# A change to a kernel

A Trainium2 kernel in raw Bass. Each change is traced through the code before it is run; then its result is given, and at the end why.

## The reference

~~~python
import numpy as np
import jax
import jax.numpy as jnp
def _softmax(x, axis=-1):
    return jax.nn.softmax(x, axis=axis)
def _gelu(x):
    return jax.nn.gelu(x, approximate=True)
def _silu(x):
    return jax.nn.silu(x)
def _sigmoid(x):
    return jax.nn.sigmoid(x)
def _layernorm(x, axis=-1, eps=1e-05):
    m = jnp.mean(x, axis=axis, keepdims=True)
    v = jnp.var(x, axis=axis, keepdims=True)
    return (x - m) / jnp.sqrt(v + eps)
def _scatter_add(tgt, idx, src, axis=0):
    return tgt.at[idx].add(src)
def _segment_sum(src, seg, n):
    return jax.ops.segment_sum(src, seg, n)
kernel_name = 'mk_gnn_ffn_d1_gnn_r8_256db6'
def setup_inputs(seed: int=0):
    np.random.seed(seed)
    _w = jnp.asarray
    def _rec_inputs():
        import jax
        import jax.numpy as jnp
        _gk = jax.random.key(seed)
        x = -8.776e-05 + 1 * jax.random.normal(jax.random.fold_in(_gk, 1), (2500, 256), jnp.float32)
        src = jax.random.randint(jax.random.fold_in(_gk, 2), (80000,), 0, 2500, jnp.int32)
        dst = jax.random.randint(jax.random.fold_in(_gk, 3), (80000,), 0, 2500, jnp.int32)
        _o = jnp.argsort(dst, stable=True)
        src = src[_o]
        dst = dst[_o]
        return (x, src, dst)
    x, src, dst = _rec_inputs()
    def _L0_gnn_setup():
        import jax, jax.numpy as jnp
        import numpy as np
        N = 2500
        E = 80000
        F_IN = 256
        H = 4
        F_OUT = 64
        NEG_SLOPE = 0.2
        key = jax.random.key(seed)
        k = jax.random.split(key, 6)
        x = jax.random.normal(k[0], (N, F_IN), jnp.float32)
        edge_src = jax.random.randint(k[1], (E,), 0, N, jnp.int32)
        edge_dst = jax.random.randint(k[2], (E,), 0, N, jnp.int32)
        W = jax.random.normal(k[3], (H, F_IN, F_OUT), jnp.float32) * (1.0 / np.sqrt(F_IN))
        a_src = jax.random.normal(k[4], (H, F_OUT), jnp.float32) * 0.1
        a_dst = jax.random.normal(k[5], (H, F_OUT), jnp.float32) * 0.1
        return {'x': x, 'edge_src': edge_src, 'edge_dst': edge_dst, 'W': W, 'a_src': a_src, 'a_dst': a_dst}
    _L0_gnn_all = _L0_gnn_setup()
    _L0_gnn_in = {k: v for k, v in _L0_gnn_all.items() if k in ('W', 'a_src', 'a_dst')}
    del _L0_gnn_all
    def _L0_ffn_setup():
        import jax, jax.numpy as jnp
        import numpy as np
        E = 8
        K = 2
        D = 256
        H = 512
        DOUT = 256
        EPS = 1e-05
        key = jax.random.key(seed)
        ks = jax.random.split(key, 9)
        s = 0.02
        return {'x': jax.random.normal(ks[0], (4, 1024, D), jnp.float32), 'gamma': 1.0 + 0.05 * jax.random.normal(ks[1], (D,), jnp.float32), 'beta': 0.05 * jax.random.normal(ks[2], (D,), jnp.float32), 'Wr': 0.01 * jax.random.normal(ks[3], (D, E), jnp.float32), 'br': jnp.zeros((E,), jnp.float32), 'W1': s * jax.random.normal(ks[4], (E, D, H), jnp.float32), 'b1': s * jax.random.normal(ks[5], (E, H), jnp.float32), 'W2': s * jax.random.normal(ks[6], (E, H, DOUT), jnp.float32), 'b2': s * jax.random.normal(ks[7], (E, DOUT), jnp.float32)}
    _L0_ffn_all = _L0_ffn_setup()
    _L0_ffn_in = {k: v for k, v in _L0_ffn_all.items() if k in ('gamma', 'beta', 'Wr', 'br', 'W1', 'b1', 'W2', 'b2')}
    del _L0_ffn_all
    return {'x': x, 'src': src, 'dst': dst, 'L0_gnn_W': _L0_gnn_in['W'], 'L0_gnn_a_src': _L0_gnn_in['a_src'], 'L0_gnn_a_dst': _L0_gnn_in['a_dst'], 'L0_ffn_gamma': _L0_ffn_in['gamma'], 'L0_ffn_beta': _L0_ffn_in['beta'], 'L0_ffn_Wr': _L0_ffn_in['Wr'], 'L0_ffn_br': _L0_ffn_in['br'], 'L0_ffn_W1': _L0_ffn_in['W1'], 'L0_ffn_b1': _L0_ffn_in['b1'], 'L0_ffn_W2': _L0_ffn_in['W2'], 'L0_ffn_b2': _L0_ffn_in['b2']}
def reference(x, src, dst, L0_gnn_W, L0_gnn_a_src, L0_gnn_a_dst, L0_ffn_gamma, L0_ffn_beta, L0_ffn_Wr, L0_ffn_br, L0_ffn_W1, L0_ffn_b1, L0_ffn_W2, L0_ffn_b2):
    import jax
    import jax.numpy as jnp
    def _L0_gnn_ref(x, edge_src, edge_dst, W, a_src, a_dst):
        import jax, jax.numpy as jnp
        import numpy as np
        N = 2500
        E = 80000
        F_IN = 256
        H = 4
        F_OUT = 64
        NEG_SLOPE = 0.2
        h = jnp.einsum('nf,hfo->nho', x, W)
        e_s = jnp.einsum('nho,ho->nh', h, a_src)
        e_d = jnp.einsum('nho,ho->nh', h, a_dst)
        scores = jax.nn.leaky_relu(e_s[edge_src] + e_d[edge_dst], NEG_SLOPE)
        m = jax.ops.segment_max(scores, edge_dst, num_segments=N)
        m = jnp.where(jnp.isfinite(m), m, 0.0)
        ex = jnp.exp(scores - m[edge_dst])
        denom = jax.ops.segment_sum(ex, edge_dst, num_segments=N)
        alpha = ex / jnp.maximum(denom[edge_dst], 1e-09)
        msg = alpha[:, :, None] * h[edge_src]
        agg = jax.ops.segment_sum(msg, edge_dst, num_segments=N)
        return jax.nn.relu(agg).reshape(N, H * F_OUT)
    def _L0_ffn_ref(x, gamma, beta, Wr, br, W1, b1, W2, b2):
        import jax, jax.numpy as jnp
        import numpy as np
        E = 8
        K = 2
        D = 256
        H = 512
        DOUT = 256
        EPS = 1e-05
        mu = jnp.mean(x, axis=-1, keepdims=True)
        var = jnp.mean(jnp.square(x - mu), axis=-1, keepdims=True)
        xn = (x - mu) * jax.lax.rsqrt(var + EPS) * gamma + beta
        logits = jnp.einsum('bsd,de->bse', xn, Wr) + br
        top_vals, top_idx = jax.lax.top_k(logits, K)
        w = jax.nn.softmax(top_vals, axis=-1)
        w_full = jnp.einsum('bsk,bske->bse', w, jax.nn.one_hot(top_idx, E, dtype=w.dtype))
        y = jnp.zeros(x.shape[:-1] + (DOUT,), x.dtype)
        for e in range(E):
            h = jax.nn.gelu(jnp.einsum('bsd,dh->bsh', xn, W1[e]) + b1[e], approximate=False)
            y_e = jnp.einsum('bsh,hd->bsd', h, W2[e]) + b2[e]
            y = y + y_e * w_full[..., e, None]
        return y
    x = x + _L0_gnn_ref(_layernorm(x, axis=-1), src, dst, L0_gnn_W, L0_gnn_a_src, L0_gnn_a_dst)
    x = x + _L0_ffn_ref(_layernorm(x, axis=-1)[None], L0_ffn_gamma, L0_ffn_beta, L0_ffn_Wr, L0_ffn_br, L0_ffn_W1, L0_ffn_b1, L0_ffn_W2, L0_ffn_b2)[0]
    return x
_drawn_inputs = setup_inputs
def setup_inputs(seed=0):
    import zlib
    import numpy as np
    out = dict(_drawn_inputs(seed))
    spreads = {'L0_ffn_br': (0.0, 0.1)}
    factors = {'L0_ffn_gamma': 5.929, 'L0_ffn_beta': 4.756, 'L0_ffn_b1': 8.0, 'L0_ffn_b2': 4.279}
    for name, (base, spread) in spreads.items():
        noise = np.random.default_rng([zlib.crc32(name.encode()), seed]).standard_normal(out[name].shape)
        drawn = base * np.exp(spread * noise) if base else spread * noise
        out[name] = jnp.asarray(drawn.astype(out[name].dtype))
    for name, factor in factors.items():
        out[name] = (out[name] * factor).astype(out[name].dtype)
    return out
~~~

## The kernel

This version passes the check below. Parts that the changes do not touch are left out, as marked.

~~~python
import concourse.bass as bass
from concourse import mybir
from contextlib import ExitStack
class Chain:
    def __init__(self, eng, sem):
        self.eng, self.sem, self.done, self.trip, self.per_trip, self.base = eng, sem, 0, 0, 0, 0
    def link(self, ins):
        self.done += 1
        ins.then_inc(self.sem, 1)
        self.eng.wait_ge(self.sem, self.done + self.trip * self.per_trip)
    def enter(self, trip, per_trip):
        self.trip, self.per_trip, self.base = trip, per_trip, self.done
    def leave(self, trips):
        assert self.done - self.base == self.per_trip, (self.done - self.base, self.per_trip)
        self.done = self.base + trips * self.per_trip
        self.trip, self.per_trip = 0, 0
def gat_moe_kernel(nc, x, src, dst, gnn_w, a_src, a_dst, gamma, beta, wr, br, w1, b1, w2, b2, out):
    fp32, bf16, i32 = mybir.dt.float32, mybir.dt.bfloat16, mybir.dt.int32
    ALU = mybir.AluOpType
    ACT = mybir.ActivationFunctionType
    AX = mybir.AxisListType
    P = 128
    N, F = x.shape
    H, _, FO = gnn_w.shape
    HF = H * FO
    KF = F // P
    E = src.shape[0]
    TPR = 5
    RL = TPR * P
    Q = E // RL
    assert Q * RL == E and Q <= P
    NB = (N + P - 1) // P
    LASTB = N - (NB - 1) * P
    CHUNKS = E // P
    G = (CHUNKS + 2 * NB - 1) // 2
    NT = 2 * G
    PH = 32
    NPH = (NT + PH - 1) // PH
    TG = (NPH * PH + P - 1) // P
    TABT = TG * P
    RING = 128
    AHEAD = 80
    SUB = P // PH
    KINDS = 3
    BT = 8
    GB = BT // 2
    NBAT = NT // BT
    PB = PH // BT
    assert NT % BT == 0 and CHUNKS * P == E and RING % PH == 0 and H * PH == P
    MW = HF + H
    NE, _, HID = w1.shape
    FC = HID // P
    BS = P
    TOP = 2
    NBLK = (TOP * N + NE * (BS - 1)) // BS
    EG = (N + BS - 1) // BS
    BIG = 1e38
    EPS = 1e-5
    h_tab = nc.dram_tensor("h_tab", (NB * P, MW), fp32).ap()
    ed_tab = nc.dram_tensor("ed_tab", (TABT * P + NB * P, H), fp32).ap()
    ed_parts = ed_tab[0:TABT * P, :].rearrange("(t i r) h -> i t (r h)", i=SUB, r=PH)
    ds_tab = nc.dram_tensor("ds_tab", (CHUNKS, 2 * P), i32).ap()
    rs_tab = nc.dram_tensor("rs_tab", (TABT, P), fp32).ap()
    chain_tab = nc.dram_tensor("chain_tab", (2, 1 + TABT * SUB), fp32).ap()
    z_tab = nc.dram_tensor("z_tab", (NB * P, F), fp32).ap()
    ys_tab = nc.dram_tensor("ys_tab", (TOP * NB * P + NBLK * BS, F), fp32).ap()
    NH = NBLK
    dst_rows = dst.rearrange("(q j) -> q j", q=Q)
    dst_chunks = dst.rearrange("(c p) -> c p", p=P)
    src_chunks = src.rearrange("(c p) -> c p", p=P)
    ctx = ExitStack()
    with ctx:
        def sb(name, shape, dt=fp32):
            return ctx.enter_context(nc.sbuf_tensor(name, shape, dt))
        def sem(name):
            return ctx.enter_context(nc.semaphore(name))
        psum = ctx.enter_context(nc.psum_tensor("psum", [P, 8, 512], fp32))
        bank = [psum[:, i, :] for i in range(8)]
        ring = sb("ring", [P, RING, MW])
        ring_flat = ring[:, :, :].rearrange("p s w -> p (s w)")
        used = [0]
        def early(width, dt=fp32):
            a = ring_flat[:, used[0]:used[0] + width]
            used[0] += width
            return a if dt == fp32 else a.bitcast(dt)
        xs0 = early(NB * F).rearrange("p (b f) -> p b f", b=NB)
        xT0 = early(4 * F).rearrange("p (u b k n) -> p u b k n", u=2, b=2, k=KF)
        h_stage = early(4 * MW).rearrange("p (u b f) -> p u b f", u=2, b=2)
        wide = HF + 2 * H
        w_ext = early(KF * wide).rearrange("p (k w) -> p k w", k=KF)
        a_bc = early(2 * HF).rearrange("p (s f) -> p s f", s=2)
        w_tmp = early(2 * HF).rearrange("p (s f) -> p s f", s=2)
        q_tmp = early(NB * Q).rearrange("p (b q) -> p b q", b=NB)
        diag = early(Q)
        ends_i = early(1, i32)
        ends_f = early(1)
        drow = early(NB * RL, i32).rearrange("p (u j) -> p u j", u=NB)
# ... lines 98 to 114 left out
        qbi = early(1, i32)
        diagS = early(NB + 1)
        S_r, lo_c, hi_c, nt, T2, off = (early(NB + 1) for _ in range(6))
        S_i, lo_i, hi_i, nt_i = (early(NB + 1, i32) for _ in range(4))
        d_off, full = early(NB), early(NB)
        tile_id, blk_of, chunk, pad, d_sub, key = (early(TG) for _ in range(6))
        chunk_i = early(TG, i32)
        cmp_t = early(TG * NB).rearrange("p (g b) -> p g b", g=TG)
        cmp_o = early(TG * NB).rearrange("p (g b) -> p g b", g=TG)
        assert used[0] <= RING * MW, used
        srcP = sb("srcP", [P, NPH * PH], i32)
        Dcol = sb("Dcol", [P, NPH * PH])
        RS_all = sb("RS_all", [P, NPH, P + 1])
        exA_flat = RS_all[:, :, :].rearrange("p f e -> p (f e)")
        X, seeds = sb("X", [P, 2, P]), sb("seeds", [P, 2, P])
        runs = sb("runs", [P, KINDS, P])
        TB = sb("TB", [P, 2, P])
        edY, Fw, Z, Ex = (sb(n, [P, P]) for n in ("edY", "Fw", "Z", "Ex"))
        part_ends, ends_T, C, carries = (sb(n, [P, PH]) for n in ("part_ends", "ends_T", "C", "carries"))
        fac = sb("fac", [P, H])
        OHB = 4
        shared = sb("shared", [P, OHB * BT * P])
        dst_oh = shared[:, 0:OHB * BT * P].rearrange("p (u t d) -> p u t d", u=OHB, t=BT)
        rows = shared[0:1, 0:2 * TABT].rearrange("p (n t) -> p n t", n=2)
        acc = sb("acc", [P, NB, MW])
        acc_flat = acc[:, :, :].rearrange("p b w -> p (b w)")
        ident = sb("ident", [P, P])
        ones = sb("ones", [P, P])
        iota_f = sb("iota_f", [P, P])
        pcol = sb("pcol", [P, 1])
        spos = sb("spos", [P, NB], i32)
        e_node = sb("e_node", [P, NB, 2 * H])
        KH = KINDS * H
        at_links = [0]
        def link_row(width, rows_=PH):
            a = links[0:rows_, at_links[0]:at_links[0] + width]
            at_links[0] += width
            return a
        links = sb("links", [P, 2400])
        rs_part = link_row(NPH * PH, P).rearrange("p (f r) -> p f r", f=NPH)
        goes = [link_row(2 * P + 1) for _ in range(2)]
# ... lines 156 to 161 left out
        old, fm, fm1 = sb("old", [1, H]), sb("fm", [1, H]), sb("fm1", [1, H])
        oh_row = sb("oh_row", [1, P])
        edB_flat = sb("tail_consts", [P, 192])[:, :]
        wr_sb = edB_flat[:, 0:KF * NE].rearrange("p (k e) -> p k e", k=KF)
        at = KF * NE
        br_bc = edB_flat[:, at:at + NE]
        NCOL = NE * FC + 2 * KF
        col_rows = edB_flat[0:NCOL, at + NE:at + NE + P]
        col_T = edB_flat[:, at + NE + P:at + NE + P + NCOL]
        b1_T = col_T[:, 0:NE * FC]
        wr_g, wr_b = (edB_flat[:, at + NE + n * KF * NE:at + NE + (n + 1) * KF * NE]
                      .rearrange("p (k e) -> p k e", k=KF) for n in range(2))
        wr_sum, wr_off = (edB_flat[:, at + NE + 2 * KF * NE + n * NE:at + NE + 2 * KF * NE + (n + 1) * NE]
                          for n in range(2))
        assert (2 * KF + 2) * NE <= P
        gamma_col, beta_col = col_T[:, NE * FC:NE * FC + KF], col_T[:, NE * FC + KF:NCOL]
        at += NE + P + NCOL
        assert at <= 192
        b2_bc = links[:, 0:NE * F].rearrange("p (e f) -> p e f", e=NE)
        used[0] = 0
        late = early
        xn1 = late(NB * F).rearrange("p (b f) -> p b f", b=NB)
        st1 = late(NB * 6).rearrange("p (b s) -> p b s", s=6)
        mean1, rstd1, shift1, tmp1, tmp2, top1, top2, w_a, w_b, valid = (late(NB) for _ in range(10))
        rden = late(NB * H).rearrange("p (b h) -> p b h", h=H)
        xT1 = late(4 * F).rearrange("p (u k b n) -> p u k b n", u=2, b=2, k=KF)
        upper = late(P)
        lg, eq, oh_a, oh_b, mask, pos_e, rank, tot = (
            late(NB * NE).rearrange("p (b e) -> p b e", e=NE) for _ in range(8))
        incl = late(NE * NB).rearrange("p (e b) -> p e b", e=NE)
        carry_on = late(NE * NB).rearrange("p (e b) -> p e b", e=NE)
        e_less = late(NE)
        n_blk, n_incl, n_excl = late(NE), late(NE), late(NE)
        assert (NPH - 1) * PH % RING == 0 and used[0] <= PH * MW
        used[0] = PH * MW
        x_again_flat = late(NB * F)
        x_again = x_again_flat.rearrange("p (b f) -> p b f", b=NB)
        w1_all = late(NE * KF * HID).rearrange("p (e w) -> p e w", e=NE)
        FREED = (RING - PH) * MW
        assert used[0] <= FREED
        W2_FIRST = (FREED - used[0]) // (FC * F)
        w2_all = late(NE * FC * F).rearrange("p (e c f) -> p e c f", e=NE, c=FC)
        raw_off = late(NB * NE).rearrange("p (b e) -> p b e", e=NE)
        gran = late(EG)
        n_cmp = late(NE * EG).rearrange("p (e g) -> p e g", e=NE)
        blk_cmp = late(NBLK * (NE - 1)).rearrange("p (j e) -> p j e", j=NBLK)
        blk_f = late(NBLK)
        blk_e = late(NBLK, i32)[0:1, :]
        PAIRS = TOP * NB
        pos_i, lane_i, col_i = (late(PAIRS, i32) for _ in range(3))
        lane_f = late(PAIRS // 2, bf16)
        col_f, lane32 = late(PAIRS), late(PAIRS)
        pair_f = late(PAIRS)
        iota_b = late(P // 2, bf16)
        CH = 10
        assert PAIRS % CH == 0
        col_eq = late(2 * CH * NH // 2, bf16).rearrange("p (u i c) -> p u i c", u=2, i=CH)
        who_b, who_t, node_f, spare = late(NH), late(NH), late(NH), late(NH)
        node_ix, dest_ix = late(NH, i32), late(NH, i32)
        parts = [0]
        def over_x(width):
            a = x_again_flat[:, parts[0]:parts[0] + width]
            parts[0] += width
            assert parts[0] <= NB * F
            return a
        XB = 8
        YB = 4
        xs_in = over_x(XB * F).rearrange("p (u f) -> p u f", u=XB)
        xsT = over_x(2 * KF * BS).rearrange("p (u k n) -> p u k n", u=2, k=KF)
        h_rows = over_x(2 * HID).rearrange("p (u h) -> p u h", u=2)
        hT = exA_flat[:, 0:2 * FC * BS]\
            .rearrange("p (u c n) -> p u c n", u=2, c=FC)
        y_out = shared[:, 0:YB * F].rearrange("p (u f) -> p u f", u=YB)
        OUT_SET = 4
        yA = xn1
        yB = w1_all.rearrange("p e w -> p (e w)")[:, 0:NB * F].rearrange("p (b f) -> p b f", b=NB)
        lane_oh = shared[:, 0:PAIRS * P // 2].bitcast(bf16).rearrange("p (i n) -> p i n", i=PAIRS)
        col_oh = exA_flat[:, 0:PAIRS * NH].bitcast(bf16).rearrange("p (i s c) -> p i s c", i=PAIRS, s=2)
        assert used[0] <= RING * MW, used
        s_const, s_pool, s_dve = sem("s_const"), sem("s_pool"), sem("s_dve")
        x_in, w_in, a_in, ends_in = (sem(n) for n in ("x_in", "w_in", "a_in", "ends_in"))
        pads_set, bigs_set, ed_filled = sem("pads_set"), sem("bigs_set"), sem("ed_filled")
        row_diag, row_ends, q_ready = sem("row_diag"), sem("row_ends"), sem("q_ready")
        qb_ready, half_ready, counted, ds_put = (sem(n) for n in ("qb_ready", "half_ready", "counted", "ds_put"))
        brow_in, S_diag, S_done = sem("brow_in"), sem("S_diag"), sem("S_done")
        chunks_ready, lay_in = sem("chunks_ready"), sem("lay_in")
        lay_ready, lay_T, lay_copied = sem("lay_ready"), sem("lay_T"), sem("lay_copied")
        cols_T, row_made, rows_in = sem("cols_T"), sem("row_made"), sem("rows_in")
# ... lines 250 to 252 left out
        X_SETS = ((0, NB),)
        wext_ready = sem("wext_ready")
        xn_ready, xT_done, xT_copied, h_done, h_copied = (
            sem(n) for n in ("xn_ready", "xT_done", "xT_copied", "h_done", "h_copied"))
        h_stored = [sem(f"h_stored{u}") for u in range(2)]
        e_copied = sem("e_copied")
        start_ready, next_done, spos_ready = sem("start_ready"), sem("next_done"), sem("spos_ready")
# ... lines 260 to 265 left out
        gates_made, turned_w, fac_used, fac_in = (sem(n) for n in ("gates_made", "turned_w", "fac_used", "fac_in"))
        gathered = [sem(f"gathered{u}") for u in range(RING // PH)]
        gap_made, fac_made, oh_row_ready, b2_in = (
            sem(n) for n in ("gap_made", "fac_made", "oh_row_ready", "b2_in"))
# ... lines 270 to 275 left out
        NSUM = len(sums)
# ... lines 277 to 279 left out
        SETS = ((0, 4), (4, 12), (12, NB))
# ... lines 281 to 300 left out
        def numbers(engine, table, first, count, lo, hi):
            return nc.values_load_multi_w_load_instructions(
                table[0:1, first:first + count], engines=[engine], min_val=lo, max_val=hi,
                skip_runtime_bounds_check_because="counts of a path that is bounded by its construction")[1]
        NCONST = 9
        LAYOUT_AT = (6, 7, 8)
        @block.sync
        def _(sp):
            with nc.allow_non_contiguous_dma(reason="one element a row"):
                sp.dma_start(ends_i[0:Q, :], dst_rows[:, RL - 1:RL]).then_inc(ends_in, 16)
            ds_rows = ds_tab.rearrange("c (n p) -> c n p", n=2)
            for n, chunks in enumerate((dst_chunks, src_chunks)):
                sp.dma_start(ds_rows[:, n, :], chunks).then_inc(ds_put, 16)
            sp.wait_ge(pads_set, 1)
            full = (NB - 1) * P
            sp.dma_start(xs0[:, 0:NB - 1, :], x[0:full, :].rearrange("(b p) f -> p b f", p=P))\
              .then_inc(x_in, 16)
            sp.dma_start(xs0[0:LASTB, NB - 1, :], x[full:N, :]).then_inc(x_in, 16)
            for k in range(KF):
                sp.dma_start(w_ext[:, k, 0:HF].rearrange("p (h o) -> p h o", h=H),
                             gnn_w[:, k * P:(k + 1) * P, :].rearrange("h f o -> f h o"))\
                  .then_inc(w_in, 16)
            for s, a in enumerate((a_src, a_dst)):
                sp.dma_start(a_bc[:, s, :], a.rearrange("h o -> (h o)").partition_broadcast(P))\
                  .then_inc(a_in, 16)
            sp.wait_ge(bigs_set, 1)
            fill = ed_tab[0:NPH * PH * P, :].rearrange("(p a) h -> p (a h)", p=P)
            for n in range(H):
                sp.dma_start(fill[:, n * NPH * PH:(n + 1) * NPH * PH], bigs).then_inc(ed_filled, 16)
            for i in range(NB // 2):
                sp.wait_ge(h_copied, i + 1)
                sp.dma_start(h_tab[2 * i * P:(2 * i + 2) * P, :].rearrange("(b p) f -> p b f", p=P),
                             h_stage[:, i % 2, :, :]).then_inc(h_stored[i % 2], 16)
                if i == LAYOUT_AT[0] + 1:
                    sp.wait_ge(lay_ready, 1)
                    sp.dma_start(rs_tab.rearrange("(g p) e -> p g e", p=P), RS_rows).then_inc(rs_stored, 16)
                    sp.wait_ge(row_made, 1)
                    sp.dma_start(rows.rearrange("a n t -> a (n t)"), row_src[0:2 * TG, :]).then_inc(rows_in, 16)
                    sp.wait_ge(flags_made, 1)
                    sp.dma_start(chain_tab[1:2, 0:1], bigs[0:1, 0:1]).then_inc(chain_put, 16)
                    for n in range(2):
                        sp.dma_start(chain_tab[n, n:n + TABT * SUB].rearrange("(g p i) -> p g i", p=P, i=SUB),
# ... lines 343 to 347 left out
            def load_chain(f):
                if f >= 2:
                    sp.wait_ge(gates_made, f - 1)
                first = f * PH * SUB
                sp.dma_start(goes[f % 2][:, 0:P], chain_tab[0, first:first + P].partition_broadcast(PH))\
                  .then_inc(chain_in[f % 2], 16)
                sp.dma_start(goes[f % 2][:, P:2 * P + 1], chain_tab[1, first:first + P + 1].partition_broadcast(PH))\
                  .then_inc(chain_in[f % 2], 16)
            def load_X(f):
                if f >= 2:
                    sp.wait_ge(seeds_laid, f - 1)
                for i in range(SUB):
                    sp.dma_start(X[i * PH:(i + 1) * PH, f % 2, :], ed_parts[i, f * PH:(f + 1) * PH, :])\
                      .then_inc(X_in[f % 2], 16)
# ... lines 362 to 377 left out
            def rows_of(table, first, lo, hi):
                return table[first + lo * P:first + hi * P, :].rearrange("(b p) f -> p b f", p=P)
            def load_w2(e):
                sp.dma_start(w2_all[:, e, :, :], w2[e, :, :].rearrange("(c p) f -> p c f", p=P))\
                  .then_inc(w2_in, 16)
# ... lines 383 to 417 left out
        def _(pool):
# ... lines 419 to 431 left out
            pool.indirect_dma_start(
                out=brow, out_offset=None, in_=dst_rows,
                in_offset=bass.IndirectOffsetOnAxis(ap=qbi[:, 0:1], axis=0)).then_inc(brow_in, 16)
            pool.wait_ge(q_ready, 1)
            for b in range(NB):
                pool.indirect_dma_start(
                    out=drow[:, b, :], out_offset=None, in_=dst_rows,
                    in_offset=bass.IndirectOffsetOnAxis(ap=qi[:, b:b + 1], axis=0)).then_inc(rows_got[b], 16)
            pool.wait_ge(chunks_ready, 1)
            pool.wait_ge(ds_put, 32)
            for g in range(TG):
                pool.indirect_dma_start(
                    out=lay[:, g, :], out_offset=None, in_=ds_tab,
                    in_offset=bass.IndirectOffsetOnAxis(ap=chunk_i[:, g:g + 1], axis=0)).then_inc(lay_in, 16)
            pool.wait_ge(spos_ready, 1)
            pool.wait_ge(ed_filled, 16 * H)
            for b in range(NB):
                if b % 2 == 0:
                    pool.wait_ge(e_copied, b // 2 + 1)
                pool.indirect_dma_start(
                    out=ed_tab, out_offset=bass.IndirectOffsetOnAxis(ap=spos[:, b:b + 1], axis=0),
                    in_=e_node[:, b, H:2 * H], in_offset=None).then_inc(ed_put, 16)
            pool.wait_ge(h_stored[0], 16 * ((NB // 2 + 1) // 2))
            pool.wait_ge(h_stored[1], 16 * (NB // 2 // 2))
            pool.wait_ge(lay_copied, 4)
            pool.wait_ge(early_over, 1)
            pool.wait_ge(rs_stored, 16)
            pool.wait_ge(rows_in, 16)
            pool.wait_ge(chain_put, 48)
            for t in range(NT):
                if t % BT == 0 and t >= AHEAD:
                    pool.wait_ge(batch_done, (t - AHEAD) // BT + 1)
                pool.indirect_dma_start(
                    out=ring[:, t % RING, :], out_offset=None, in_=h_tab,
                    in_offset=bass.IndirectOffsetOnAxis(ap=srcP[:, t:t + 1], axis=0))\
                    .then_inc(gathered[t // PH % len(gathered)], 16)
            def fetch_slots(j):
                u = j % XB
                if j >= XB:
                    pool.wait_ge(xsT_done, j - XB + 1)
                pool.indirect_dma_start(
                    out=xs_in[:, u, :], out_offset=None, in_=z_tab,
                    in_offset=bass.IndirectOffsetOnAxis(ap=node_ix[:, j:j + 1], axis=0)).then_inc(xs_got[u], 16)
            def put_slots(j):
                pool.wait_ge(y_ready, j + 1)
                pool.indirect_dma_start(
                    out=ys_tab, out_offset=bass.IndirectOffsetOnAxis(ap=dest_ix[:, j:j + 1], axis=0),
                    in_=y_out[:, j % YB, :], in_offset=None).then_inc(y_put[j % YB], 16)
            pool.wait_ge(where_ready, 1)
# ... lines 481 to 483 left out
            for j in range(NBLK):
                if j and j + XB - 1 < NBLK:
                    fetch_slots(j + XB - 1)
                put_slots(j)
        @block.tensor
        def _(pe):
# ... lines 490 to 496 left out
            def transposes(i):
                pe.wait_ge(xn_ready, 2 * i + 2)
                if i >= 2:
                    pe.wait_ge(xT_copied, i - 1)
                for b in range(2):
                    for k in range(KF):
                        last = pe.transpose(bank[i % 2][:, (b * KF + k) * P:(b * KF + k + 1) * P],
                                            xs0[:, 2 * i + b, k * P:(k + 1) * P], ident[:, :])
                last.then_inc(xT_done, 1)
            def project(i):
                pe.wait_ge(xT_copied, i + 1)
                if i >= 2:
                    pe.wait_ge(h_copied, i - 1)
                for b in range(2):
                    for k in range(KF):
                        last = pe.matmul(bank[2 + 2 * (i % 2) + b][:, 0:wide], xT0[:, i % 2, b, k, :],
                                         w_ext[:, k, :], start=(k == 0), stop=(k == KF - 1))
                last.then_inc(h_done, 1)
# ... lines 515 to 542 left out
            def factor(f):
                pe.wait_ge(oh_row_ready, f)
                if f > 1:
                    pe.wait_ge(fac_used, f - 1)
                return pe.matmul(soft[:, 0:H], oh_row[:, :], fm1[:, :], start=True, stop=True)
            def batch(n):
                pe.wait_ge(weighed, n + 1)
                pe.wait_ge(oh_made, n + 1)
                for g in range(GB):
                    G_at = n * GB + g
                    if G_at >= NSUM:
                        pe.wait_ge(flushed, G_at - NSUM + 1)
                    for r in range(2):
                        t = n * BT + 2 * g + r
                        pe.matmul(sums[G_at % NSUM][:, 0:MW], dst_oh[:, n % OHB, 2 * g + r, :],
                                  ring[:, t % RING, :], start=(r == 0), stop=(r == 1))
                pe.drain().then_inc(batch_done, 1)
            pe.wait_ge(consts_in, 16 * 5)
            pe.transpose(bank[7][:, 0:NCOL], col_rows, ident[0:NCOL, 0:NCOL])\
              .then_inc(b1_T_done, 1)
            pe.wait_ge(wrg_ready, 1)
            for n, w in enumerate((wr_g, wr_b)):
                for k in range(KF):
                    last = pe.matmul(bank[7][:, n * NE:(n + 1) * NE], ones[:, :], w[:, k, :],
                                     start=(k == 0), stop=(k == KF - 1))
# ... lines 568 to 589 left out
            def router(i):
                pe.wait_ge(xT1_copied, i + 1)
                for b in range(2):
                    at = (2 * i + b) * NE
                    for k in range(KF):
                        last = pe.matmul(bank[2][:, at:at + NE], xT1[:, i % 2, k, b, :], wr_g[:, k, :],
                                         start=(k == 0), stop=(k == KF - 1))
                last.then_inc(logits_done, 1)
# ... lines 598 to 677 left out
        def _(act):
            def count(b):
                act.wait_ge(rows_got[b], 16)
                act.activation(drow[:, b, :], drow[:, b, :], ACT.Sign, scale=-1.0, bias=node_half[:, b:b + 1],
                               accum_out=start[:, b:b + 1]).then_inc(counted, 1)
            def x_root(n):
                lo, hi = X_SETS[n]
                act.wait_ge(var_ready, n + 1)
                act.activation(rstd[:, lo:hi], sm1[:, lo:hi], ACT.Sqrt).then_inc(std_ready, 1)
            def turned(i):
                act.wait_ge(xT_done, i + 1)
                if i >= 2:
                    act.wait_ge(h_done, i - 1)
                act.activation(xT0[:, i % 2, :, :, :].rearrange("p b k n -> p (b k n)"), bank[i % 2],
                               ACT.Copy).then_inc(xT_copied, 1)
            act.wait_ge(half_ready, 1)
            for b in range(12):
# ... lines 695 to 704 left out
            def layout_copies(n):
                act.wait_ge(lay_T, n + 1)
                width = NPH * PH
                if n == 0:
                    act.activation(Dcol[:, 0:4 * P], soft, ACT.Copy).then_inc(lay_copied, 1)
                elif n == 1:
                    act.activation(Dcol[:, 4 * P:width], soft[:, 0:width - 4 * P], ACT.Copy)\
                       .then_inc(lay_copied, 1)
                    act.activation(srcP[:, 0:2 * P], soft[:, 2 * P:4 * P], ACT.Copy).then_inc(lay_copied, 1)
                else:
                    act.activation(srcP[:, 2 * P:width], soft[:, 0:width - 2 * P], ACT.Copy)\
                       .then_inc(lay_copied, 1)
            for i in range(NB // 2):
                if 1 < i + 1 < NB // 2:
                    turned(i + 1)
                act.wait_ge(h_done, i + 1)
                two = psum[:, 2 + 2 * (i % 2):4 + 2 * (i % 2), :]
                act.activation(e_node[:, 2 * i:2 * i + 2, :], two[:, :, HF:wide], ACT.Copy)\
                   .then_inc(e_copied, 1)
                if i >= 2:
                    act.wait_ge(h_stored[i % 2], 16 * (i // 2))
                act.activation(h_stage[:, i % 2, :, :], two[:, :, 0:MW], ACT.Copy).then_inc(h_copied, 1)
                if i in LAYOUT_AT:
                    layout_copies(LAYOUT_AT.index(i))
                if i == LAYOUT_AT[0]:
                    act.wait_ge(cols_T, 1)
                    act.activation(row_src[0:2 * TG, :], bank[7][0:2 * TG, 256:256 + P], ACT.Copy)\
                       .then_inc(row_made, 1)
            def one_hots(n):
                if n >= OHB:
                    act.wait_ge(batch_done, n - OHB + 1)
# ... lines 736 to 743 left out
            def lay_seeds(f):
                act.wait_ge(X_in[f % 2], 16 * SUB * (f // 2 + 1))
                if f >= 2:
                    act.wait_ge(z_ready, f - 1)
                act.activation(seeds[:, f % 2, :].rearrange("p (h r) -> p h r", h=H),
                               X[:, f % 2, :].rearrange("p (r h) -> p h r", h=H), ACT.Copy).then_inc(seeds_laid, 1)
            def exponents(f):
                act.wait_ge(z_ready, f + 1)
                if f:
                    act.wait_ge(turned_w, f)
                act.activation(Ex[:, :], Z[:, :], ACT.Exp).then_inc(ex_ready, 1)
                if f:
                    act.wait_ge(gap_made, f)
                    act.activation(fm[:, :], old[:, :], ACT.Exp).then_inc(fac_made, 1)
            act.wait_ge(rs_in, 16 * SUB)
            act.activation(RS_all[:, :, 0:P].rearrange("p f (h r) -> p f h r", h=H),
                           rs_part.unsqueeze(2).broadcast_to([P, NPH, H, PH]), ACT.Copy).then_inc(rs_laid, 1)
            act.wait_ge(lay_copied, 4)
            act.wait_ge(rows_read, 1)
# ... lines 763 to 781 left out
            def root(n):
                lo, hi = SETS[n]
                act.wait_ge(var_ready, n + 1 + len(X_SETS))
                act.activation(rstd1[:, lo:hi], tmp1[:, lo:hi], ACT.Sqrt).then_inc(std_ready, 1)
            def normalise(n):
                act.wait_ge(norm_ready, n + 1)
                for b in range(*SETS[n]):
                    act.activation(xn1[:, b, :], acc[:, b, 0:HF], ACT.Identity, scale=rstd1[:, b:b + 1],
                                   bias=shift1[:, b:b + 1]).then_inc(normed, 1)
            def nodes_T(lo, hi):
                for i in range(lo, hi):
                    act.wait_ge(xT1_done, i + 1)
                    if i >= 2:
                        act.wait_ge(logits_done, i - 1)
                    act.activation(xT1[:, i % 2, :, :, :].rearrange("p k b n -> p (k b n)"), bank[i % 2],
                                   ACT.Copy).then_inc(xT1_copied, 1)
            nodes_T(0, 5)
            root(0)
# ... lines 800 to 838 left out
                act.dma_start(yB[:, lo:whole, :],
                              ys_tab[first + lo * P:first + whole * P, :].rearrange("(b p) f -> p b f", p=P))\
                   .then_inc(yB_in[n], 16)
            first = (NB + NB - 1) * P
            act.dma_start(yB[0:LASTB, NB - 1, :], ys_tab[first:first + LASTB, :]).then_inc(yB_in[-1], 16)
        @block.vector
        def _(v):
            c = Chain(v, s_dve)
            v.memset(xs0[:, NB - 1, :], 0.0).then_inc(pads_set, 1)
            v.memset(bigs, -BIG).then_inc(bigs_set, 1)
            for t in (part_ends, C):
                v.memset(t[:, :], 0.0)
            v.memset(A_row[:, 0:1], -BIG)
            v.memset(D_row[:, P:P + 1], -BIG)
            v.memset(RS_all[:, :, P:P + 1], -BIG)
            v.wait_ge(ends_in, 16)
            c.link(v.tensor_copy(ends_f[0:Q, :], ends_i[0:Q, :]))
            v.wait_ge(s_const, NCONST)
            v.tensor_scalar(diag[0:Q, :], ident[0:Q, 0:Q], ends_f[0:Q, 0:1], None, ALU.mult)\
# ... lines 858 to 917 left out
            def x_normal(lo, hi):
                for b in range(lo, hi):
                    v.tensor_scalar(xs0[:, b, :], xs0[:, b, :], mean[:, b:b + 1], rstd[:, b:b + 1],
                                    ALU.subtract, ALU.mult).then_inc(xn_ready, 1)
# ... lines 922 to 982 left out
            def flush(n):
                blks = numbers(mybir.EngineType.DVE, blk_i, n * GB, GB, 0, NB - 1)
                v.wait_ge(batch_done, n + 1)
                for g in range(GB):
                    a = acc[:, bass.ds(blks[g], 1), :].rearrange("p b w -> p (b w)")
                    v.tensor_tensor(a, a, sums[(n * GB + g) % NSUM][:, 0:MW], ALU.add).then_inc(flushed, 1)
                    v.wait_ge(flushed, n * GB + g + 1)
            def gates(f):
                w, before, behind = goes[f % 2][:, 0:P], goes[f % 2][:, P:2 * P], goes[f % 2][:, P + 1:2 * P + 1]
                v.wait_ge(chain_in[f % 2], 32 * (f // 2 + 1))
                v.tensor_tensor(gF, w, before, ALU.add)
                v.tensor_tensor(gB, w, behind, ALU.add)
                v.tensor_scalar(cF, before, mF[:, 0:1], None, ALU.mult)
                v.tensor_scalar(cB, behind, mB[:, 0:1], None, ALU.mult).then_inc(gates_made, 1)
                v.wait_ge(seeds_laid, f + 1)
                c.link(v.tensor_tensor_scan(runs[:, 2, :], RS_all[:, f, 0:P], seeds[:, f % 2, :], -BIG,
                                            ALU.add, ALU.max))
                v.wait_ge(gates_made, f + 1)
            def weights(f):
                rs, rs_back, at = RS_all[:, f, 0:P], RS_all[:, f, 1:P + 1][:, ::-1], f * PH % RING
                tiles = min(PH, NT - f * PH)
                v.wait_ge(gathered[f % len(gathered)], 16 * (PH * (f // len(gathered)) + tiles))
                es, top = TB[:, 0, :], TB[:, 1, :]
                c.link(v.transpose(es.rearrange("p (h t) -> p h t", h=H),
                                   ring[:, at:at + PH, HF:MW].rearrange("p t h -> p h t")))
                v.tensor_tensor_scan(runs[:, 0, :], rs, es, -BIG, ALU.add, ALU.max)
                c.link(v.tensor_tensor_scan(runs[:, 1, :], rs_back, es[:, ::-1], -BIG, ALU.add, ALU.max))
                c.link(v.tensor_copy(part_ends[:, 0:KH], runs[:, :, :].rearrange("p n e -> p (n e)")[:, PH - 1::PH]))
                c.link(v.transpose(ends_T[:, :], part_ends[:, :]))
                for i in range(SUB):
                    last = v.tensor_copy(E_row[0:KH, i::SUB], ends_T[i * PH:i * PH + KH, :])
                c.link(last)
                v.tensor_tensor_scan(A_row[0:KH, 1:P + 1], gF[0:KH], E_row[0:KH], A_row[0:KH, 0:1], ALU.add, ALU.max)
                c.link(v.tensor_tensor_scan(D_row[0:KH, 0:P][:, ::-1], gB[0:KH][:, ::-1], E_row[0:KH][:, ::-1],
                                            -BIG, ALU.add, ALU.max))
                v.scalar_tensor_tensor(t1[0:KH], A_row[0:KH, 0:P], mF[0:KH, 0:1], cF[0:KH], ALU.mult, ALU.add)
                c.link(v.scalar_tensor_tensor(t2[0:KH], D_row[0:KH, 1:P + 1], mB[0:KH, 0:1], cB[0:KH],
                                              ALU.mult, ALU.add))
                for i in range(SUB):
                    last = v.tensor_tensor(C[i * PH:i * PH + KH, :], t1[0:KH, i::SUB], t2[0:KH, i::SUB], ALU.add)
                c.link(last)
                c.link(v.transpose(carries[:, :], C[:, :]))
                starts = runs[:, 0::2, 0::PH]
                c.link(v.tensor_tensor(starts, starts, carries[:, 0:4 * H].rearrange("p (n h) -> p n h", n=2)[:, :, 0:H],
                                       ALU.max))
                v.tensor_tensor_scan(Fw[:, :], rs, runs[:, 0, :], -BIG, ALU.add, ALU.max)
                c.link(v.tensor_tensor_scan(edY[:, :], rs, runs[:, 2, :], -BIG, ALU.add, ALU.max))
                c.link(v.tensor_tensor(Fw[:, PH - 1::PH], Fw[:, PH - 1::PH], carries[:, H:2 * H][:, ::-1], ALU.max))
                c.link(v.tensor_tensor_scan(top[:, ::-1], rs_back, Fw[:, ::-1], -BIG, ALU.add, ALU.max))
                if f:
                    v.tensor_tensor(old[:, :], carries[0:1, 0:H], edY[0:1, 0::PH], ALU.add)
                c.link(v.tensor_tensor(TB[:, :, :], TB[:, :, :], edY[:, :].unsqueeze(1).broadcast_to([P, 2, P]), ALU.add))
                c.link(v.scalar_tensor_tensor(TB[:, :, :], TB[:, :, :], 0.2, TB[:, :, :], ALU.mult, ALU.max))
                v.tensor_tensor(Z[:, :], es, top, ALU.subtract).then_inc(z_ready, 1)
                if f:
                    c.link(v.scalar_tensor_tensor(old[:, :], old[:, :], 0.2, old[:, :], ALU.mult, ALU.max))
                    v.tensor_tensor(old[:, :], old[:, :], top[0:1, 0::PH], ALU.subtract).then_inc(gap_made, 1)
                    v.tensor_scalar(oh_row[:, :], iota_f[0:1, :], d_first[:, f:f + 1], None, ALU.is_equal)
                c.link(v.tensor_copy(A_row[0:KH, 0:1], A_row[0:KH, P:P + 1]))
            def factor(f):
                if f:
                    v.wait_ge(fac_made, f)
                    v.tensor_scalar(fm1[:, :], fm[:, :], -1.0, None, ALU.add).then_inc(oh_row_ready, 1)
            def turn(f):
                v.wait_ge(ex_ready, f + 1)
                v.transpose(exP[:, f % 2, :], Ex[:, :]).then_inc(turned_w, 1)
            def rescale(f):
                blk = numbers(mybir.EngineType.DVE, blk_i, f * PH // 2, 1, 0, NB - 1)[0]
                v.tensor_scalar(fac[:, :], soft[:, 0:H], 1.0, None, ALU.add).then_inc(fac_used, 1)
                v.wait_ge(fac_used, f)
                num = acc[:, bass.ds(blk, 1), 0:HF].rearrange("p b (h o) -> p (b h) o", h=H)
                den = acc[:, bass.ds(blk, 1), HF:MW].rearrange("p b h -> p (b h)")
                v.tensor_tensor(num, num, fac[:, :].unsqueeze(2).broadcast_to([P, H, FO]), ALU.mult)
                c.link(v.tensor_tensor(den, den, fac[:, :], ALU.mult))
            def weigh(n):
                f, t0 = n // PB, n * BT
                at, of = t0 % RING, t0 % PH
                if n % PB == 0:
                    v.wait_ge(turned_w, f + 1)
                ex = exP[:, f % 2, :].rearrange("p (h t) -> p t h", h=H)[:, of:of + BT, :]
                msg = ring[:, at:at + BT, 0:HF].rearrange("p t (h o) -> p t h o", h=H)
                v.tensor_tensor(msg, msg, ex.unsqueeze(3).broadcast_to([P, BT, H, FO]), ALU.mult)
                v.tensor_copy(ring[:, at:at + BT, HF:MW], ex).then_inc(weighed, 1)
            v.wait_ge(rs_laid, 1)
            v.wait_ge(acc_zeroed, 1)
            v.wait_ge(lay_copied, 4)
# ... lines 1069 to 1120 left out
            def sum_x(n):
                lo, hi = SETS[n]
                of = slice(lo, hi)
                c.link(v.tensor_tensor(x1_h[:, of, :, :], x1_h[:, of, :, :],
                                       rden[:, of, :].unsqueeze(3).broadcast_to([P, hi - lo, H, FO]), ALU.mult))
                v.wait_ge(x_again_in[n], 48 if hi == NB else 16)
                v.scalar_tensor_tensor(x1[:, of, :], x1[:, of, :], 0.0, x_again[:, of, :], ALU.max, ALU.add)\
                 .then_inc(x1_made, 1)
# ... lines 1129 to 1144 left out
            def scales(n):
                of = slice(*SETS[n])
                v.wait_ge(std_ready, n + 1 + len(X_SETS))
                c.link(v.reciprocal(rstd1[:, of], rstd1[:, of]))
                v.scalar_tensor_tensor(shift1[:, of], mean1[:, of], -1.0, rstd1[:, of],
                                       ALU.mult, ALU.mult).then_inc(norm_ready, 1)
# ... lines 1151 to 1169 left out
            def each_b(t):
                return t.unsqueeze(1).broadcast_to([P, NB, NE])
            def each_e(t):
                return t.unsqueeze(2).broadcast_to([P, NB, NE])
# ... lines 1174 to 1255 left out
            def turned_copy(j):
                u = j % 2
                v.wait_ge(xsT_done, j + 1)
                if j >= 2:
                    v.wait_ge(l1_done, j - 1)
                for k in range(KF):
                    v.tensor_scalar(xsT[:, u, k, :], bank[u][:, k * P:(k + 1) * P], gamma_col[:, k:k + 1],
                                    beta_col[:, k:k + 1], ALU.mult, ALU.add).then_inc(xsT_copied, 1)
            def rows_copy(j):
                u = j % 2
                v.wait_ge(l1_done, j + 1)
                if j >= 2:
                    v.wait_ge(hT_done, j - 1)
                v.tensor_copy(h_rows[:, u, :], bank[2 + u][:, 0:HID]).then_inc(rows_copied, 1)
            def add_b2(j):
                e = v.value_load(blk_e[0:1, j:j + 1], min_val=0, max_val=NE - 1)
                v.wait_ge(l2_done, j + 1)
                if j >= YB:
                    v.wait_ge(y_put[j % YB], 16 * (j // YB))
                v.tensor_tensor(y_out[:, j % YB, :], bank[6 + j % 2][:, 0:F],
                                b2_bc[:, bass.ds(e, 1), :].rearrange("p e f -> p (e f)"), ALU.add)\
                 .then_inc(y_ready, 1)
# ... lines 1278 to 1299 left out
_INS = ["x", "src", "dst", "L0_gnn_W", "L0_gnn_a_src", "L0_gnn_a_dst", "L0_ffn_gamma", "L0_ffn_beta",
        "L0_ffn_Wr", "L0_ffn_br", "L0_ffn_W1", "L0_ffn_b1", "L0_ffn_W2", "L0_ffn_b2"]
def kernel(**inputs):
# ... lines 1303 to 1308 left out
    for name in _INS:
        a = _np.ascontiguousarray(inputs[name])
        arrays[f"in_{name}"] = a
        args.append(nc.dram_tensor(f"in_{name}", a.shape, _mybir.dt.from_np(a.dtype), kind="ExternalInput").ap())
    x = inputs["x"]
    args.append(nc.dram_tensor("out", x.shape, _mybir.dt.from_np(_np.dtype("float32")), kind="ExternalOutput").ap())
# ... lines 1315 to 1318 left out
~~~

## The check

Each version is built for the chip and then run in the instruction-level simulator with its race detector on. The run must end, and the outputs must be finite and agree with the reference within bounds. A version can fail by a data race, a semaphore race, a deadlock, NaN or inf, wrong values, a read of memory that it has not written, or a refusal by the build. The simulator fills memory that was never written with NaN and refuses most reads of bytes that still belong to an earlier tile.

## Change 1, to the kernel above

~~~diff
--- before.py
+++ after.py
@@ -38,7 +38,7 @@
     NPH = (NT + PH - 1) // PH
     TG = (NPH * PH + P - 1) // P
     TABT = TG * P
-    RING = 128
+    RING = 96
     AHEAD = 80
     SUB = P // PH
     KINDS = 3
@@ -48,6 +48,8 @@
     PB = PH // BT
     assert NT % BT == 0 and CHUNKS * P == E and RING % PH == 0 and H * PH == P
     MW = HF + H
+    ROW = HF + 16
+    SPACE = RING * ROW + 8192
     NE, _, HID = w1.shape
     FC = HID // P
     BS = P
@@ -56,7 +58,7 @@
     EG = (N + BS - 1) // BS
     BIG = 1e38
     EPS = 1e-5
-    h_tab = nc.dram_tensor("h_tab", (NB * P, MW), fp32).ap()
+    h_tab = nc.dram_tensor("h_tab", (NB * P, ROW), fp32).ap()
     ed_tab = nc.dram_tensor("ed_tab", (TABT * P + NB * P, H), fp32).ap()
     ed_parts = ed_tab[0:TABT * P, :].rearrange("(t i r) h -> i t (r h)", i=SUB, r=PH)
     ds_tab = nc.dram_tensor("ds_tab", (CHUNKS, 2 * P), i32).ap()
@@ -68,6 +70,8 @@
     dst_rows = dst.rearrange("(q j) -> q j", q=Q)
     dst_chunks = dst.rearrange("(c p) -> c p", p=P)
     src_chunks = src.rearrange("(c p) -> c p", p=P)
+    def slot(t):
+        return (t + PH) % RING
     ctx = ExitStack()
     with ctx:
         def sb(name, shape, dt=fp32):
@@ -76,8 +80,9 @@
             return ctx.enter_context(nc.semaphore(name))
         psum = ctx.enter_context(nc.psum_tensor("psum", [P, 8, 512], fp32))
         bank = [psum[:, i, :] for i in range(8)]
-        ring = sb("ring", [P, RING, MW])
-        ring_flat = ring[:, :, :].rearrange("p s w -> p (s w)")
+        space = sb("space", [P, SPACE])
+        ring_flat = space[:, :]
+        ring = ring_flat[:, 0:RING * ROW].rearrange("p (s w) -> p s w", s=RING)
         used = [0]
         def early(width, dt=fp32):
             a = ring_flat[:, used[0]:used[0] + width]
@@ -85,7 +90,7 @@
             return a if dt == fp32 else a.bitcast(dt)
         xs0 = early(NB * F).rearrange("p (b f) -> p b f", b=NB)
         xT0 = early(4 * F).rearrange("p (u b k n) -> p u b k n", u=2, b=2, k=KF)
-        h_stage = early(4 * MW).rearrange("p (u b f) -> p u b f", u=2, b=2)
+        h_stage = early(4 * ROW).rearrange("p (u b f) -> p u b f", u=2, b=2)
         wide = HF + 2 * H
         w_ext = early(KF * wide).rearrange("p (k w) -> p k w", k=KF)
         a_bc = early(2 * HF).rearrange("p (s f) -> p s f", s=2)
@@ -121,7 +126,7 @@
         chunk_i = early(TG, i32)
         cmp_t = early(TG * NB).rearrange("p (g b) -> p g b", g=TG)
         cmp_o = early(TG * NB).rearrange("p (g b) -> p g b", g=TG)
-        assert used[0] <= RING * MW, used
+        assert used[0] <= SPACE, used
         srcP = sb("srcP", [P, NPH * PH], i32)
         Dcol = sb("Dcol", [P, NPH * PH])
         RS_all = sb("RS_all", [P, NPH, P + 1])
@@ -192,15 +197,15 @@
         carry_on = late(NE * NB).rearrange("p (e b) -> p e b", e=NE)
         e_less = late(NE)
         n_blk, n_incl, n_excl = late(NE), late(NE), late(NE)
-        assert (NPH - 1) * PH % RING == 0 and used[0] <= PH * MW
-        used[0] = PH * MW
+        assert slot((NPH - 1) * PH) == 0 and slot((NPH - 2) * PH) == 2 * PH and used[0] <= PH * ROW
+        used[0] = PH * ROW
         x_again_flat = late(NB * F)
         x_again = x_again_flat.rearrange("p (b f) -> p b f", b=NB)
-        w1_all = late(NE * KF * HID).rearrange("p (e w) -> p e w", e=NE)
-        FREED = (RING - PH) * MW
+        FREED = 2 * PH * ROW
         assert used[0] <= FREED
         W2_FIRST = (FREED - used[0]) // (FC * F)
         w2_all = late(NE * FC * F).rearrange("p (e c f) -> p e c f", e=NE, c=FC)
+        assert FREED <= used[0]
         raw_off = late(NB * NE).rearrange("p (b e) -> p b e", e=NE)
         gran = late(EG)
         n_cmp = late(NE * EG).rearrange("p (e g) -> p e g", e=NE)
@@ -218,6 +223,9 @@
         col_eq = late(2 * CH * NH // 2, bf16).rearrange("p (u i c) -> p u i c", u=2, i=CH)
         who_b, who_t, node_f, spare = late(NH), late(NH), late(NH), late(NH)
         node_ix, dest_ix = late(NH, i32), late(NH, i32)
+        assert used[0] <= RING * ROW, used
+        used[0] = RING * ROW
+        w1_all = late(NE * KF * HID).rearrange("p (e w) -> p e w", e=NE)
         parts = [0]
         def over_x(width):
             a = x_again_flat[:, parts[0]:parts[0] + width]
@@ -237,7 +245,7 @@
         yB = w1_all.rearrange("p e w -> p (e w)")[:, 0:NB * F].rearrange("p (b f) -> p b f", b=NB)
         lane_oh = shared[:, 0:PAIRS * P // 2].bitcast(bf16).rearrange("p (i n) -> p i n", i=PAIRS)
         col_oh = exA_flat[:, 0:PAIRS * NH].bitcast(bf16).rearrange("p (i s c) -> p i s c", i=PAIRS, s=2)
-        assert used[0] <= RING * MW, used
+        assert used[0] <= SPACE, used
         s_const, s_pool, s_dve = sem("s_const"), sem("s_pool"), sem("s_dve")
         x_in, w_in, a_in, ends_in = (sem(n) for n in ("x_in", "w_in", "a_in", "ends_in"))
         pads_set, bigs_set, ed_filled = sem("pads_set"), sem("bigs_set"), sem("ed_filled")
@@ -329,8 +337,8 @@
                 sp.dma_start(fill[:, n * NPH * PH:(n + 1) * NPH * PH], bigs).then_inc(ed_filled, 16)
             for i in range(NB // 2):
                 sp.wait_ge(h_copied, i + 1)
-                sp.dma_start(h_tab[2 * i * P:(2 * i + 2) * P, :].rearrange("(b p) f -> p b f", p=P),
-                             h_stage[:, i % 2, :, :]).then_inc(h_stored[i % 2], 16)
+                sp.dma_start(h_tab[2 * i * P:(2 * i + 2) * P, 0:MW].rearrange("(b p) f -> p b f", p=P),
+                             h_stage[:, i % 2, :, 0:MW]).then_inc(h_stored[i % 2], 16)
                 if i == LAYOUT_AT[0] + 1:
                     sp.wait_ge(lay_ready, 1)
                     sp.dma_start(rs_tab.rearrange("(g p) e -> p g e", p=P), RS_rows).then_inc(rs_stored, 16)
@@ -462,7 +470,7 @@
                 if t % BT == 0 and t >= AHEAD:
                     pool.wait_ge(batch_done, (t - AHEAD) // BT + 1)
                 pool.indirect_dma_start(
-                    out=ring[:, t % RING, :], out_offset=None, in_=h_tab,
+                    out=ring[:, slot(t), :], out_offset=None, in_=h_tab,
                     in_offset=bass.IndirectOffsetOnAxis(ap=srcP[:, t:t + 1], axis=0))\
                     .then_inc(gathered[t // PH % len(gathered)], 16)
             def fetch_slots(j):
@@ -555,7 +563,7 @@
                     for r in range(2):
                         t = n * BT + 2 * g + r
                         pe.matmul(sums[G_at % NSUM][:, 0:MW], dst_oh[:, n % OHB, 2 * g + r, :],
-                                  ring[:, t % RING, :], start=(r == 0), stop=(r == 1))
+                                  ring[:, slot(t), 0:MW], start=(r == 0), stop=(r == 1))
                 pe.drain().then_inc(batch_done, 1)
             pe.wait_ge(consts_in, 16 * 5)
             pe.transpose(bank[7][:, 0:NCOL], col_rows, ident[0:NCOL, 0:NCOL])\
@@ -723,7 +731,7 @@
                    .then_inc(e_copied, 1)
                 if i >= 2:
                     act.wait_ge(h_stored[i % 2], 16 * (i // 2))
-                act.activation(h_stage[:, i % 2, :, :], two[:, :, 0:MW], ACT.Copy).then_inc(h_copied, 1)
+                act.activation(h_stage[:, i % 2, :, 0:MW], two[:, :, 0:MW], ACT.Copy).then_inc(h_copied, 1)
                 if i in LAYOUT_AT:
                     layout_copies(LAYOUT_AT.index(i))
                 if i == LAYOUT_AT[0]:
@@ -999,7 +1007,7 @@
                                             ALU.add, ALU.max))
                 v.wait_ge(gates_made, f + 1)
             def weights(f):
-                rs, rs_back, at = RS_all[:, f, 0:P], RS_all[:, f, 1:P + 1][:, ::-1], f * PH % RING
+                rs, rs_back, at = RS_all[:, f, 0:P], RS_all[:, f, 1:P + 1][:, ::-1], slot(f * PH)
                 tiles = min(PH, NT - f * PH)
                 v.wait_ge(gathered[f % len(gathered)], 16 * (PH * (f // len(gathered)) + tiles))
                 es, top = TB[:, 0, :], TB[:, 1, :]
@@ -1056,7 +1064,7 @@
                 c.link(v.tensor_tensor(den, den, fac[:, :], ALU.mult))
             def weigh(n):
                 f, t0 = n // PB, n * BT
-                at, of = t0 % RING, t0 % PH
+                at, of = slot(t0), t0 % PH
                 if n % PB == 0:
                     v.wait_ge(turned_w, f + 1)
                 ex = exP[:, f % 2, :].rearrange("p (h t) -> p t h", h=H)[:, of:of + BT, :]
~~~

### Trace

1. The diff in order.
   - `RING` goes 128→96. `ROW = HF + 16` = 272 and `SPACE` = 96·272+8192 = 34304 floats are new.
   - `h_tab` rows widen 260→272.
   - `slot(t) = (t + 32) % 96` is new.
   - `ring` becomes a view of the first 26112 floats of `space`; `h_stage` takes 4·272.
   - The late layout changes: `PH * ROW`, `FREED = 2 * PH * ROW`, `w1_all` moved past the ring.
   - The `h_tab` store and the ACT copy into `h_stage` write only `0:MW`.
   - The gather, the matmul, `weights` and `weigh` index through `slot`.
   - Without a diff line, `gathered` shrinks from 4 to 3 semaphores through `RING // PH`.

2. Constants: NB=20, CHUNKS=625, G=332, NT=664, NPH=21, TG=6, MW=260, NBLK=47, PB=4. `RING % PH` = 0. `slot(640)` = 672%96 = 0 and `slot(608)` = 640%96 = 64 = 2·PH, so both placement asserts hold. Every multiple of 32 maps to 0, 32 or 64, so `at:at+PH` and `at:at+BT` never wrap.

3. Can a gather overwrite a tile still in use? The line is `if t % BT == 0 and t >= AHEAD: pool.wait_ge(batch_done, (t - AHEAD) // BT + 1)`.
   - t=0..79 go to slots 32..95 and 0..15, all distinct.
   - t=80 waits for 1 and writes slots 16..23, still unused.
   - t=96 waits for 3 and writes slots 32..39, the tiles of batch 0, which is done.
   - t=320 waits for 31; slots 64..71 held tiles 224..231, batch 28, done.
   - t=656 waits for 73; slots 16..23 held tiles 560..567, batch 70, done.
   - `batch_done` sits on a PE drain after the matmuls, and the matmuls follow `weighed`. Drain waits for the engine to go idle, as the Trainium skill's PSUM page states. The reuse is ordered.

4. Can the smaller ring deadlock? Phase f needs tile 32f+31. Its last wait is (32f+24−80)//8+1 = 4f−6 batches, all of earlier phases. `AHEAD` did not change, and 80+8 tiles fit in 96 slots. No cycle arises.

5. Can three `gathered` semaphores mix phases? Phase f waits on `gathered[f % 3]` for 16·(32·(f//3)+tiles).
   - f=0: 512. f=3: 1024. f=10: index 1, 16·(96+32)=2048.
   - f=20: index 2, 16·(192+24)=3456; phases 2,5,8,11,14,17 give 3072 and the 24 tiles of phase 20 give 384.
   - The first increment of phase f+3 comes from t=32f+96, behind `batch_done` ≥ 4f+3. Batch 4f+2 needs `weigh`, hence `weights(f)` past its wait. The full count is therefore reached before later increments, which avoids the shared-semaphore trap of the DMA page.

6. Phase 20 gathers 24 tiles, while `weights` transposes 32. Slots 24..31 held tiles 568..575 of phase 17, since `slot(544)` = 0. They were gathered and already replaced in `HF:MW` by finite `ex`. Their last reader before that transpose is batch 71, and no printed load targets that area before the end.

7. Late layout in floats.
   - The first group sums to 5120+120+200+80+1024+128+1280+320+8+24 = 8304 ≤ 8704.
   - `x_again` is 8704..13824. `FREED` = 17408, and `W2_FIRST` = 3584//1024 = 3, as before.
   - `w2_all` is 13824..22016; its first three experts end at 16896, inside slots 32..63 (phase 18). The rest meets slots 64..95 (phase 19).
   - The small tables end at 23855 ≤ 26112. `w1_all` is 26112..34304, exactly `SPACE`.
   - The waits for these loads are in left-out SP lines. Formerly `FREED` covered phases 17 and 18; a wait for phase 18 still suffices. One that released `x_again` after phase 17 alone would not, but no printed line shows such a split.

8. Early layout against the first gathers. Previously t<80 wrote floats 0..20800; now it reaches 8704..26112 too, so the end of `drow` (about 11411..24211) and buffers behind it are overwritten sooner. The printed waits are `h_stored`, `lay_copied` 4, `early_over`, `rs_stored`, `rows_in` and `chain_put` 48. They cover the staging, `lay`, `RS_rows`, `row_src` and the `bigs` read into `chain_tab`; the fill reads of `bigs` are covered by `ed_filled`. What `early_over` follows is left out; its name and place make it the general release. Early buffers past 26112 are no longer reached by gathers.

9. Space is close, so bytes per partition are added. `space` 137216, `srcP` and `Dcol` 5376, `RS_all` 10836, `X` and `seeds` 2048, `runs` 1536, `TB` 1024, four [P,P] 2048, four [P,PH] 512, `fac` 16, `shared` 16384, `acc` 20800, three constants 1536, `pcol`+`spos` 84, `e_node` 640, `links` 9600, `old`/`fm`/`fm1` 48, `oh_row` 512, `tail_consts` 768: 210984. Usable is about 212,800, leaving about 1,800. `exP`, `blk_i` and `d_first` have unseen homes; if `exP` is its own 1024 bytes and `blk_i` its own 1328, the total would pass the limit. They may be views of something else, so this stays an open risk of a build refusal.

10. Who writes the padding? `h_tab[..., 0:MW]` is stored, so columns 260..271 of `h_tab` are never written, while the gather copies all 272 columns. NaN fill moves into `ring[:, slot, 260:272]`. Readers: matmul `ring[:, slot(t), 0:MW]`, transpose `HF:MW`, message `0:HF`, and the `tensor_copy` writes `HF:MW`. None touches the pad. The late views over those bytes hold tables and weights that must be written before use anyway. No arithmetic consumes the NaN. Whether the DMA copy alone is refused cannot be read from the code; the stated refusal concerns bytes of an earlier tile, and `h_tab` has none.

11. Operand legality: `two[:, :, 0:MW]` into `h_stage[:, u, :, 0:MW]` has matching [128,2,260] shapes. The store has three matching dims with contiguous 1040-byte runs. The gather has 272 on both sides, and the full row keeps the indirect stride equal to the table row. The matmul output of 260 columns still fits one bank.

12. Weighing. Slots, counts and late offsets all agree. The riskiest new access is the gather of unwritten columns 260..271; the line that contains it is `ring[:, slot(t), 0:MW]`, with `HF:MW` in `weights`. Remaining risks are that copy being rejected as NaN or as an unwritten read, the tight byte total, and the unseen waits. With no printed line that fails, the forecast is a narrow pass.

Verdict before the run: it passes the check (chance of passing: 60 in 100).

### Result

The version produced NaN or inf.

~~~text
NonfiniteError: h_tab has 1536 nan elements, 4.411764705882353% of the runs that the gather moves
~~~

## Trying a fix

Step 10 found it. The 1536 NaNs are 128 rows times the 12 pad columns, and 12/272 is the 4.4117 percent; the gather itself is refused. The repair must fill the pad of `h_stage` and store whole rows, which keeps `ROW` and the indirect stride.

~~~diff
--- before.py
+++ after.py
@@ -338,6 +338,6 @@
             for i in range(NB // 2):
                 sp.wait_ge(h_copied, i + 1)
-                sp.dma_start(h_tab[2 * i * P:(2 * i + 2) * P, 0:MW].rearrange("(b p) f -> p b f", p=P),
-                             h_stage[:, i % 2, :, 0:MW]).then_inc(h_stored[i % 2], 16)
+                sp.dma_start(h_tab[2 * i * P:(2 * i + 2) * P, :].rearrange("(b p) f -> p b f", p=P),
+                             h_stage[:, i % 2, :, :]).then_inc(h_stored[i % 2], 16)
                 if i == LAYOUT_AT[0] + 1:
                     sp.wait_ge(lay_ready, 1)
@@ -853,4 +853,5 @@
         def _(v):
             c = Chain(v, s_dve)
+            v.memset(h_stage[:, :, :, MW:ROW], 0.0)
             v.memset(xs0[:, NB - 1, :], 0.0).then_inc(pads_set, 1)
             v.memset(bigs, -BIG).then_inc(bigs_set, 1)
~~~

Ten stores now write all 272 columns of all 2560 rows. The pad memset precedes the one that raises `pads_set`, for which SP waits before any store, the pattern `weigh` uses with `weighed`. ACT leaves the pad alone, so zeros last. No space or count changes. What remains is a second fault behind the refused gather: the wait behind `early_over`, or a late load released after phase 17. A pass is more likely than not. Chance of passing: 77 in 100.

The patched version passed the check.

The run confirms that with the pad written and stored whole the gather is accepted, and that no second fault showed behind it, in the simulator; the patched version was not run on a chip. The patch cures the unwritten read with no added wait, through the existing `pads_set`. It gives up only the store's narrower `0:MW` rows; `ROW` and the ring layout stay. The two hunks were not tested apart. Two details of the plan need narrowing. Of SP's stores, only the ten into `h_tab` matter here, and they follow the wait for `pads_set`; the two into `ds_tab` are issued before it. What the check demands is that the pad columns of `h_tab` be written before the gather reads them; filling them through `h_stage` is one way to do that, not the only one.

## Why change 1 failed

The deciding rule is in the check's text: a read of memory that the version has not written can fail it, and such memory is NaN. A gather that merely copies the pad is already such a read. In the kernel before the change the table was `MW` wide, and the ten stores filled every row completely.

On a chip the pad would hold leftover bytes. The printed ring readers take `0:MW`, `0:HF` or `HF:MW`, so by the code no result would change; only the checker objects (not run on a chip).

The trace in hindsight. Step 10 found the exact bytes and the exact reader, then dismissed them: "No arithmetic consumes the NaN". It assumed that only arithmetic on NaN counts. It also said "the stated refusal concerns bytes of an earlier tile", which leaves out half of the check's text: "a read of memory that it has not written" is listed as well. Comparing the store's `0:MW` with the gather's full row of `h_tab` settled the case on any schedule. Step 12 then listed this as a remaining risk and still forecast a pass, although nothing printed closed it.

The build refusal feared in step 9 did not occur: this version reached the simulator, and the patched version, with the same sizes, passed. The open risk of step 8, that earlier gathers overwrite early buffers, and that of step 7, a late load released too soon, did not show in the passing run either. The slot and semaphore arithmetic in steps 3 and 5 holds.

To carry over. When a change pads the rows of a DRAM table, compare the columns stored with the columns that each gather moves; under a checker that fills unwritten memory with NaN, an unwritten pad that is merely copied can already fail.
